# Re-timing of the per-step projection schedule: K, Q and V units moved to new slots, a separate schedule for step 1, and matching moves of the layer-norm, context-turn and DMA-issue steps

A Trainium2 kernel in raw Bass, reviewed for correctness before it was run.

## The reference

~~~python
import numpy as np
import jax
import jax.numpy as jnp
def _softmax(x, axis=-1):
    return jax.nn.softmax(x, axis=axis)
def _gelu(x):
    return jax.nn.gelu(x, approximate=True)
def _silu(x):
    return jax.nn.silu(x)
def _sigmoid(x):
    return jax.nn.sigmoid(x)
def _layernorm(x, axis=-1, eps=1e-05):
    m = jnp.mean(x, axis=axis, keepdims=True)
    v = jnp.var(x, axis=axis, keepdims=True)
    return (x - m) / jnp.sqrt(v + eps)
def _scatter_add(tgt, idx, src, axis=0):
    return tgt.at[idx].add(src)
def _segment_sum(src, seg, n):
    return jax.ops.segment_sum(src, seg, n)
kernel_name = 'mk_flamingo_gated_d1_seqx_r2_9e9e82'
def setup_inputs(seed: int=0):
    np.random.seed(seed)
    _w = jnp.asarray
    def _rec_inputs():
        import jax
        import jax.numpy as jnp
        _rk = jax.random.key(seed)
        x = 7.22e-05 + 1 * jax.random.normal(jax.random.fold_in(_rk, 1), (32, 256, 512), jnp.float32)
        _lenS = 256 - jax.random.randint(jax.random.fold_in(_rk, 7), (32,), 0, max(1, 256 // 4) + 1, jnp.int32)
        _lenS2 = 256 - jax.random.randint(jax.random.fold_in(_rk, 8), (32,), 0, max(1, 256 // 4) + 1, jnp.int32)
        _ctx_1024P = jax.random.normal(jax.random.fold_in(_rk, 11), (32, 16, 512), jnp.float32)
        _ctx_1024c = jax.random.dirichlet(jax.random.fold_in(_rk, 511), 0.3 * jnp.ones((16,), jnp.float32), (32, 256))
        _ctx_1024t = jnp.einsum('bsk,bkd->bsd', _ctx_1024c, _ctx_1024P)
        _ctx_1024t = _ctx_1024t * jax.lax.rsqrt(jnp.mean(jnp.square(_ctx_1024t)) + 1e-12) * 0.953939
        ctx_1024 = 4.13588e-05 + 0.999923 * (_ctx_1024t + 0.3 * jax.random.normal(jax.random.fold_in(_rk, 611), (32, 256, 512), jnp.float32))
        _g = jax.random.normal(jax.random.fold_in(_rk, 9001), (2, 1), jnp.float32)
        _g = jnp.sign(_g) * jnp.maximum(jnp.abs(_g), 1.0) + (_g == 0) * 1.0
        g_xattn = _g[0]
        g_ffn = _g[1]
        return (x, ctx_1024, g_xattn, g_ffn)
    x, ctx_1024, g_xattn, g_ffn = _rec_inputs()
    def _L0_xattn_setup():
        import jax, jax.numpy as jnp
        import numpy as np
        D_MODEL = 512
        H = 16
        D_K = D_MODEL // H
        B = 4
        S = 1024
        key = jax.random.key(seed)
        ks = jax.random.split(key, 11)
        s = 1.0 / np.sqrt(D_MODEL)
        return {'q': jax.random.normal(ks[0], (B, S, D_MODEL), jnp.float32), 'k': jax.random.normal(ks[1], (B, S, D_MODEL), jnp.float32), 'v': jax.random.normal(ks[2], (B, S, D_MODEL), jnp.float32), 'w_q': jax.random.normal(ks[3], (D_MODEL, D_MODEL), jnp.float32) * s, 'b_q': jnp.zeros((D_MODEL,), jnp.float32), 'w_k': jax.random.normal(ks[4], (D_MODEL, D_MODEL), jnp.float32) * s, 'b_k': jnp.zeros((D_MODEL,), jnp.float32), 'w_v': jax.random.normal(ks[5], (D_MODEL, D_MODEL), jnp.float32) * s, 'b_v': jnp.zeros((D_MODEL,), jnp.float32), 'w_o': jax.random.normal(ks[6], (D_MODEL, D_MODEL), jnp.float32) * s, 'b_o': jnp.zeros((D_MODEL,), jnp.float32)}
    _L0_xattn_all = _L0_xattn_setup()
    _L0_xattn_in = {k: v for k, v in _L0_xattn_all.items() if k in ('w_q', 'b_q', 'w_k', 'b_k', 'w_v', 'b_v', 'w_o', 'b_o')}
    del _L0_xattn_all
    def _L0_ffn_setup():
        import jax, jax.numpy as jnp
        import numpy as np
        BLOCK_SIZE = 32
        FP6_E2M3_MAX = 7.5
        def _build_fp6_e2m3_grid():
            vals = set()
            for bits in range(64):
                s = bits >> 5 & 1
                e = bits >> 3 & 3
                m = bits & 7
                v = m / 8.0 if e == 0 else (1.0 + m / 8.0) * 2.0 ** (e - 1)
                vals.add(-v if s else v)
            return np.array(sorted(vals), dtype=np.float32)
        _GRID = jnp.asarray(_build_fp6_e2m3_grid())
        def _nearest_on_grid(x, grid):
            idx = jnp.clip(jnp.searchsorted(grid, x), 0, grid.shape[0] - 1)
            idx_lo = jnp.maximum(idx - 1, 0)
            v_hi = grid[idx]
            v_lo = grid[idx_lo]
            return jnp.where(jnp.abs(x - v_lo) <= jnp.abs(x - v_hi), v_lo, v_hi)
        def _mx_quantize(t, eps=1e-30):
            rows, K = t.shape
            blocks = t.reshape(rows, K // BLOCK_SIZE, BLOCK_SIZE)
            scales = jnp.maximum(jnp.max(jnp.abs(blocks), axis=-1) / FP6_E2M3_MAX, eps)
            q = _nearest_on_grid(blocks / scales[..., None], _GRID)
            return (q, scales)
        key = jax.random.key(seed)
        k1, k2, k3 = jax.random.split(key, 3)
        x = jax.random.normal(k1, (8, 4096, 512), dtype=jnp.float32)
        weight = jax.random.normal(k2, (512, 512), dtype=jnp.float32) * 0.02
        bias = jax.random.normal(k3, (512,), dtype=jnp.float32) * 0.02
        return {'x': x, 'weight': weight, 'bias': bias}
    _L0_ffn_all = _L0_ffn_setup()
    _L0_ffn_in = {k: v for k, v in _L0_ffn_all.items() if k in ('weight', 'bias')}
    del _L0_ffn_all
    return {'x': x, 'ctx_1024': ctx_1024, 'g_xattn': g_xattn, 'g_ffn': g_ffn, 'L0_xattn_w_q': _L0_xattn_in['w_q'], 'L0_xattn_b_q': _L0_xattn_in['b_q'], 'L0_xattn_w_k': _L0_xattn_in['w_k'], 'L0_xattn_b_k': _L0_xattn_in['b_k'], 'L0_xattn_w_v': _L0_xattn_in['w_v'], 'L0_xattn_b_v': _L0_xattn_in['b_v'], 'L0_xattn_w_o': _L0_xattn_in['w_o'], 'L0_xattn_b_o': _L0_xattn_in['b_o'], 'L0_ffn_weight': _L0_ffn_in['weight'], 'L0_ffn_bias': _L0_ffn_in['bias']}
def reference(x, ctx_1024, g_xattn, g_ffn, L0_xattn_w_q, L0_xattn_b_q, L0_xattn_w_k, L0_xattn_b_k, L0_xattn_w_v, L0_xattn_b_v, L0_xattn_w_o, L0_xattn_b_o, L0_ffn_weight, L0_ffn_bias):
    import jax
    import jax.numpy as jnp
    def _L0_xattn_ref(q, k, v, w_q, b_q, w_k, b_k, w_v, b_v, w_o, b_o):
        import jax, jax.numpy as jnp
        import numpy as np
        D_MODEL = 512
        H = 16
        D_K = D_MODEL // H
        B = 4
        S = 1024
        Bq, Sq, _ = q.shape
        query = q @ w_q.T + b_q
        key_ = k @ w_k.T + b_k
        value = v @ w_v.T + b_v
        query = query.reshape(Bq, Sq, H, D_K).transpose(0, 2, 1, 3)
        key_ = key_.reshape(Bq, Sq, H, D_K).transpose(0, 2, 1, 3)
        value = value.reshape(Bq, Sq, H, D_K).transpose(0, 2, 1, 3)
        scale = 1.0 / jnp.sqrt(jnp.asarray(D_K, query.dtype))
        scores = jnp.einsum('bhqd,bhkd->bhqk', query, key_) * scale
        causal = jnp.tril(jnp.ones((Sq, Sq), bool))
        scores = jnp.where(causal[None, None], scores, -jnp.inf)
        attn = jax.nn.softmax(scores, axis=-1)
        x = jnp.einsum('bhqk,bhkd->bhqd', attn, value)
        x = x.transpose(0, 2, 1, 3).reshape(Bq, Sq, H * D_K)
        return x @ w_o.T + b_o
    def _L0_ffn_ref(x, weight, bias):
        import jax, jax.numpy as jnp
        import numpy as np
        BLOCK_SIZE = 32
        FP6_E2M3_MAX = 7.5
        def _build_fp6_e2m3_grid():
            vals = set()
            for bits in range(64):
                s = bits >> 5 & 1
                e = bits >> 3 & 3
                m = bits & 7
                v = m / 8.0 if e == 0 else (1.0 + m / 8.0) * 2.0 ** (e - 1)
                vals.add(-v if s else v)
            return np.array(sorted(vals), dtype=np.float32)
        _GRID = jnp.asarray(_build_fp6_e2m3_grid())
        def _nearest_on_grid(x, grid):
            idx = jnp.clip(jnp.searchsorted(grid, x), 0, grid.shape[0] - 1)
            idx_lo = jnp.maximum(idx - 1, 0)
            v_hi = grid[idx]
            v_lo = grid[idx_lo]
            return jnp.where(jnp.abs(x - v_lo) <= jnp.abs(x - v_hi), v_lo, v_hi)
        def _mx_quantize(t, eps=1e-30):
            rows, K = t.shape
            blocks = t.reshape(rows, K // BLOCK_SIZE, BLOCK_SIZE)
            scales = jnp.maximum(jnp.max(jnp.abs(blocks), axis=-1) / FP6_E2M3_MAX, eps)
            q = _nearest_on_grid(blocks / scales[..., None], _GRID)
            return (q, scales)
        batch_shape = x.shape[:-1]
        in_features = x.shape[-1]
        x2 = x.astype(jnp.float32).reshape(-1, in_features)
        w2 = weight.astype(jnp.float32)
        xq, xs = _mx_quantize(x2)
        wq, ws = _mx_quantize(w2)
        xd = (xq * xs[..., None]).reshape(x2.shape)
        wd = (wq * ws[..., None]).reshape(w2.shape)
        out = xd @ wd.T + bias
        return out.reshape(*batch_shape, -1)
    x = x + jnp.tanh(g_xattn[0]) * _L0_xattn_ref(_layernorm(x, axis=-1), ctx_1024, ctx_1024, L0_xattn_w_q, L0_xattn_b_q, L0_xattn_w_k, L0_xattn_b_k, L0_xattn_w_v, L0_xattn_b_v, L0_xattn_w_o, L0_xattn_b_o)
    x = x + jnp.tanh(g_ffn[0]) * _L0_ffn_ref(_layernorm(x, axis=-1), L0_ffn_weight, L0_ffn_bias)
    return x
_drawn_inputs = setup_inputs
def setup_inputs(seed=0):
    import zlib
    import numpy as np
    out = dict(_drawn_inputs(seed))
    spreads = {'L0_xattn_b_q': (0.0, 0.428),
     'L0_xattn_b_k': (0.0, 0.8),
     'L0_xattn_b_v': (0.0, 0.1),
     'L0_xattn_b_o': (0.0, 0.1)}
    factors = {'L0_ffn_bias': 3.556}
    for name, (base, spread) in spreads.items():
        noise = np.random.default_rng([zlib.crc32(name.encode()), seed]).standard_normal(out[name].shape)
        drawn = base * np.exp(spread * noise) if base else spread * noise
        out[name] = jnp.asarray(drawn.astype(out[name].dtype))
    for name, factor in factors.items():
        out[name] = (out[name] * factor).astype(out[name].dtype)
    return out
~~~

## The kernel before

This version passed the check below.

Parts that the change does not touch are left out, as marked.

~~~python
from contextlib import ExitStack
import concourse.bass as bass
from concourse import mybir
F32 = mybir.dt.float32
F32R = mybir.dt.float32r
BF16 = mybir.dt.bfloat16
F8 = mybir.dt.float8e4
ALU = mybir.AluOpType
ACT = mybir.ActivationFunctionType
AX = mybir.AxisListType
P = 128
HEADS = 16
LN_EPS = 1e-5
FP6_MAX = 7.5
SCALE_MIN = 1e-30
FP6_BLOCK = 32
MASKED = 1e37
GRID = 2.0 ** -6
TIE = 2.0 ** -20
SLOTS = HEADS
GROUP = 4
PT_LAG = 3
AV_HEADS = 2 * GROUP
AV_SLOTS = (11, 3)
AV_STEPS = (2, 3)
LAGS = {("q", 0): 1, ("q", 1): 2, ("k", 0): 1, ("k", 1): 1, ("v", 0): 1, ("v", 1): 1, ("o", 0): 3, ("o", 1): 3,
        ("f", 0): 4, ("f", 1): 4, ("dT", 0): 4, ("dT", 1): 4, ("xT", 0): 1, ("xT", 1): 1}
SLOT_WORK = ("q1 q1 q1", "dT0 q1 k0", "k0 k0 k0", "dT1", "f0 f0 f0", "f0 f1 f1", "f1 f1", "xT0 xT1 o0 o0", "o0 o0 o1",
             "o1 o1 o1", "q0 q0 q0", "q0", "v0 v0 v0 v0", "k1 k1 k1", "k1 v1 v1", "v1 v1")
LAST_O = ((1, ("dT", 0)), (4, ("dT", 1)), (4, ("o", 0)), (5, ("o", 1)), (9, ("f", 0)), (10, ("f", 1)))
BANKS = 4
WAKING = (12, 16)
PARTS = {"cT": 1, "xT": 1, "dT": 1, "q": 4, "k": 4, "v": 4, "o": 4, "f": 4}
WEIGHT_SLOTS = {"k": (1, (0, 0, 0, 0)), "q": (1, (4, 4, 4, 4)), "v": (1, (6, 9, 9, 9)), "o": (1, (10, 12, 12, 13)),
                "f": (1, (13, 14, 14, 14))}
BIAS_SLOT = 1
ADD_SLOT = 14
WSCALE_SLOT = 8
ROUND_SLOT = 11
STAGES = 5
XB_SLOTS = (5, 6)
LN1_SLOT = SLOTS - 2
XN_SLOTS = (1, 3)
QUAD = 32
TURN_SLOTS = (5, 6)
TURN_SLOTS_1 = (12, 13)
X_RING = 5
P_RING = 4
def fused_kernel(nc, x, ctx_in, g_xattn, g_ffn, w_q, b_q, w_k, b_k, w_v, b_v, w_o, b_o, w_f, b_f, out):
    B, S, D = x.shape
    T = S // P
    KC = D // P
    DK = D // HEADS
    NB = D // FP6_BLOCK
    NQ = P // QUAD
    SCALE = -float(DK) ** -0.5
    STEPS = B + STAGES - 1
    WEIGHTS = "kqvof"
    w_dram = dict(zip(WEIGHTS, (w_k, w_q, w_v, w_o, w_f)))
    STACK_DMAS = 3 * GROUP // 2
    assert T == 2 and GROUP * DK == P and KC * GROUP == HEADS
    def live(b):
        return not isinstance(b, int) or 0 <= b < B
    usual = [(s, (name[:-1], int(name[-1]))) for s in range(SLOTS) for name in SLOT_WORK[s].split()]
    assert all(sum(unit == u for _, u in usual) == PARTS[unit[0]] for unit in LAGS)
    work = {}
    for i in range(STEPS):
        if i == B + 2:
            for s, (kind, half) in LAST_O:
                work.setdefault((i, s), []).extend((kind, half, i - LAGS[kind, half], p) for p in range(PARTS[kind]))
        else:
            part_of = dict.fromkeys(LAGS, 0)
            for s, unit in usual:
                if live(i - LAGS[unit]):
                    work.setdefault((i, s), []).append((*unit, i - LAGS[unit], part_of[unit]))
                part_of[unit] += 1
    work[1, 0] = [("cT", half, 0, 0) for half in range(T)] + work.get((1, 0), [])
    taken = []
    for i in range(STEPS):
        for s in range(SLOTS):
            taken += [("av", r, i - AV_STEPS[r]) for r in range(2) if s == AV_SLOTS[r] and live(i - AV_STEPS[r])]
            taken += [(kind, half, b) for kind, half, b, part in work.get((i, s), ()) if part == 0]
            if (i, s) == (1, ADD_SLOT):
                taken.append(("bias", 0, 0))
    place_of = {who: n for n, who in enumerate(taken)}
    def at(i, n):
        return isinstance(i, int) and i == n
    def some(n):
        return not isinstance(n, int) or n > 0
    with ExitStack() as es:
        def sb(name, shape, dt=F32):
            return es.enter_context(nc.sbuf_tensor(name, shape, dt))
        def pb(name):
            return es.enter_context(nc.psum_tensor(name, [P, 512], F32))
        def sem(name):
            return es.enter_context(nc.semaphore(name))
        w_hi = {n: sb(f"w{n}_hi", [P, KC, D], F32R) for n in WEIGHTS}
        w_lo = {n: sb(f"w{n}_lo", [P, KC, D], F32R) for n in WEIGHTS}
        ident = sb("ident", [P, P])
        causal = sb("causal", [P, 2 * P], BF16)
        minus_half = sb("minus_half", [P, T])
        gates = sb("gates", [P, 2])
        gate = sb("gate", [P, 2])
        bias_q = sb("bias_q", [P, KC])
        bias_k = sb("bias_k", [P, KC])
        bias_v = sb("bias_v", [P, KC])
# ... lines 107 to 121 left out
        k_lo = sb("k_lo", [P, 2, S], F32R)
        q_stack = sb("q_stack", [3 * DK, HEADS, S], F32R)
        k_stack = sb("k_stack", [3 * DK, HEADS, S], F32R)
        vs = sb("vs", [P, 2, T, D])
        all_probs = sb("all_probs", [P, P_RING + AV_HEADS, 3 * P])
        probs = all_probs[:, :P_RING, :]
        probsT = all_probs[:, P_RING:, :]
        neg_max = sb("neg_max", [P, 2, T, HEADS])
        den = sb("den", [P, 2, T, HEADS])
        rden = sb("rden", [P, 2, T, HEADS])
        oT_hi = sb("oT_hi", [P, KC, S], F32R)
        oT_lo = sb("oT_lo", [P, KC, S], F32R)
# ... lines 134 to 189 left out
        hi_ok = {k: sem(f"{k}_hi_ok") for k in ("xT", "cT", "dT", "q", "k", "oT")}
        left = {k: sem(f"{k}_left") for k in ("xT", "cT", "dT", "q", "k", "v", "o", "f")}
        s_done = sem("s_done")
        max_ok = sem("max_ok")
        p_ok = sem("p_ok")
        rden_ok = sem("rden_ok")
# ... lines 196 to 209 left out
        def batch_of(t, b):
            return t[bass.ds(b, 1), :, :].rearrange("o (t p) d -> p (o t) d", p=P)
        def wide(a, n):
            return a.unsqueeze(2).to_broadcast([P, a.shape[1], n])
        def blocks(a):
            return a.rearrange("p (n w) -> p n w", w=FP6_BLOCK)
        def column(b):
            return b.rearrange("(c p) -> p c", p=P)
        def across(b):
            return b.partition_broadcast(P)
        def for_steps(step):
            for i in range(STEPS):
                step(i, i)
        def weight_chunks(i, slot):
            for n, w in enumerate(WEIGHTS):
                for c, its_slot in enumerate(WEIGHT_SLOTS[w][1]):
                    if at(i, WEIGHT_SLOTS[w][0]) and slot == its_slot:
                        yield KC * n + c, w, c
        def place(ph, lag):
            return (ph - lag) % X_RING
        def side(ph, lag):
            return (ph - lag) % 2
        def transposed_head(i, s):
            lag = 2 if s >= PT_LAG else 3
            return lag, i - lag, (s - PT_LAG) % SLOTS
        def turn_slots(b):
            return TURN_SLOTS_1 if b == 1 else TURN_SLOTS if b > 1 else ()
        def finished(i, s, ago=1):
            n = SLOTS * i + s - ago
            for kind, half, b, part in work.get((n // SLOTS, n % SLOTS), ()):
                if part == PARTS[kind] - 1:
                    yield kind, half, b
        def bank_of(kind, half, b):
            return proj[place_of[kind, half, b] % BANKS]
        def bank_before(kind, half, b):
            n = place_of[kind, half, b] - BANKS
            return taken[n] if n >= 0 else None
        block = es.enter_context(nc.Block())
        @block.sync
        def _(sp):
            def load_weight(w):
                for n, arrived in enumerate(raw_in[w]):
                    cols = slice(n * D // 2, (n + 1) * D // 2)
                    sp.dma_start(raw[w][:, :, cols],
                                 w_dram[w][:, cols].rearrange("(c p) d -> p c d", p=P)).then_inc(arrived, 16)
            def load_first():
                sp.dma_start(c_rows, batch_of(ctx_in, 0)).then_inc(c_in, 16)
                load_weight("k")
                sp.dma_start(xs[:, 0, :, :], batch_of(x, 0)).then_inc(x_in, 16)
                load_weight("q")
                for t, src in ((gates[:, 0:1], g_xattn), (gates[:, 1:2], g_ffn)):
                    sp.dma_start(t, across(src)).then_inc(small_in, 16)
                for t, src in ((bias_q, b_q), (bias_k, b_k), (bias_v, b_v)):
                    sp.dma_start(t[:, :], column(src), allow_slow_non_contiguous=True).then_inc(small_in, 16)
                load_weight("v")
                for n, arrived in enumerate(raw_in["f"]):
                    sp.dma_start(raw["f"][:, 2 * n:2 * n + 2, :],
                                 w_f[n * S:(n + 1) * S, :].rearrange("(c p) d -> p c d", p=P)).then_inc(arrived, 16)
                for t, src in ((add_o, b_o), (add_f, b_f)):
                    sp.dma_start(t[:, :], across(src)).then_inc(added_in, 16)
                sp.wait_ge(wT_done, KC * (WEIGHTS.index("q") + 1))
                load_weight("o")
            def context(b):
                for g in range(NQ):
                    sp.dma_start(c_quads[g * QUAD:(g + 1) * QUAD, :, :],
                                 ctx_in[b, :, g * P:(g + 1) * P].rearrange("(n l) d -> l n d", l=QUAD)).then_inc(
                                     c_in, 16)
            def stack(kind, b, pair):
                dst, sources = (q_stack, (q_hi, q_lo, q_hi)) if kind == "q" else (k_stack, (k_hi, k_hi, k_lo))
                for j in range(GROUP):
                    for r, src in enumerate(sources):
                        h = 2 * GROUP * pair + j
                        sp.dma_start(dst[r * DK:(r + 1) * DK, h:h + GROUP + 1:GROUP, :].bitcast(F32),
                                     src[j * DK:(j + 1) * DK, :, :].bitcast(F32)).then_inc(
                                         stacked[kind][pair][j // 2], 16)
            def step(i, ph):
                if live(i - 2):
                    if some(n := HEADS * (i - 2)):
                        sp.wait_ge(max_ok, n)
                    sp.wait_ge(left["k"], 2 * (i - 2) + 2)
                    stack("k", i - 2, 1)
                if at(i, 0):
                    load_first()
                elif live(i):
                    if i == 1:
                        sp.wait_ge(done["cT"], 2)
                    else:
                        sp.wait_ge(turned, 2 * (i - 1))
                    context(i)
                    if i == 1:
                        sp.wait_ge(xn_ok, 2)
                    elif 1 < i < X_RING:
                        sp.wait_ge(wT_done, KC * len(WEIGHTS))
                    elif i >= X_RING:
                        sp.wait_ge(out_moved, 16 * T * (i - X_RING + 1))
                    sp.dma_start(xs[:, place(ph, 0), :, :], batch_of(x, i)).then_inc(x_in, 16)
                if live(i - 2):
                    sp.wait_ge(left["q"], 2 * (i - 2) + 2)
                    stack("q", i - 2, 1)
                if live(i - 4):
                    for half in range(T):
                        sp.wait_ge(left["f"], 2 * (i - 4) + half + 1)
                        sp.dma_start(out[i - 4, half * P:(half + 1) * P, :], xs[:, place(ph, 4), half, :]).then_inc(
                            out_moved, 16)
                b = i - 1
                if live(b):
                    if some(b):
                        sp.wait_ge(max_ok, HEADS * (b - 1) + HEADS // 2)
                    else:
                        sp.wait_ge(left["k"], 2 * b + 1)
                    stack("k", b, 0)
                    sp.wait_ge(left["q"], 2 * b + 1)
                    stack("q", b, 0)
            for_steps(step)
            sp.wait_ge(out_moved, 16 * T * B)
        @block.gpsimd
        def _(pool):
            nc.gpsimd.memset(ident[:, :], 0.0).then_inc(consts, 1)
            nc.gpsimd.memset(causal[:, :], 0.0).then_inc(consts, 1)
            nc.gpsimd.memset(minus_half[:, :], -0.5).then_inc(consts, 1)
            pool.wait_ge(consts, 3)
            nc.gpsimd.affine_select(out=ident[:, :], in_=ident[:, :], compare_op=ALU.not_equal, fill=1.0, base=0,
                                    pattern=[[-1, P]], channel_multiplier=1).then_inc(ident_ok, 1)
            nc.gpsimd.affine_select(out=causal[:, P:], in_=causal[:, P:], compare_op=ALU.is_ge, fill=MASKED, base=0,
                                    pattern=[[-1, P]], channel_multiplier=1).then_inc(ident_ok, 1)
            def divide(b, h, sd):
                pool.wait_ge(rden_ok, HEADS * b + h + 1)
                for t, cols in enumerate((slice(0, P), slice(P, 3 * P))):
                    p = probs[:, h % P_RING, cols]
                    last = nc.gpsimd.tensor_tensor(p, p, rden[:, sd, t, h:h + 1].to_broadcast([P, (1 + t) * P]),
                                                   ALU.mult)
                last.then_inc(div_ok, 1)
            def deviation(b, t):
                pool.wait_ge(va2, 2 * b + t + 1)
                nc.gpsimd.tensor_tensor(rstd2[:, t:t + 1], var2[:, t:t + 1], minus_half[:, t:t + 1],
                                        ALU.pow).then_inc(rs2, 1)
            def deviation_in(b):
                pool.wait_ge(va1, b + 1)
                nc.gpsimd.tensor_tensor(rstd1[:, :], var1[:, :], minus_half[:, :], ALU.pow).then_inc(rs1, 1)
# ... lines 349 to 356 left out
                nc.gpsimd.tensor_tensor(blocks(yz[:, t, :]), blocks(y8[:, t, :]),
                                        wide(blk_up[:, t * NB:(t + 1) * NB], FP6_BLOCK),
                                        ALU.mult).then_inc(xd_ok, 1)
            def with_bias(b, t):
                pool.wait_ge(y_ok, 2 * b + t + 1)
                x1 = xs[:, b % X_RING, t, :]
                nc.gpsimd.tensor_tensor(x1, x1, add_f[:, :], ALU.add).then_inc(xf_ok, 1)
            def context_lo(b, t):
                pool.wait_ge(hi_ok["cT"], 2 * b + t + 1)
                tok = slice(t * P, (t + 1) * P)
                nc.gpsimd.tensor_tensor(cT_lo[:, b % 2, :, tok], cols[:, t, :, :], cT_hi[:, b % 2, :, tok].bitcast(F32),
                                        ALU.subtract).then_inc(left["cT"], 1)
            def step(i, ph):
                if at(i, 1):
                    pool.wait_ge(wscale_ok, 4)
                    nc.gpsimd.tensor_tensor(blocks(wf_rows), blocks(wf_rows), wide(wblk_inv, FP6_BLOCK),
                                            ALU.mult).then_inc(wz_ok, 1)
                    pool.wait_ge(w8_ok, 1)
                    nc.gpsimd.tensor_tensor(blocks(wf_rows), blocks(w8_rows), wide(wblk_up, FP6_BLOCK),
                                            ALU.mult).then_inc(wd_ok, 1)
                for s in range(SLOTS):
                    for t, turn_slot in enumerate(turn_slots(i)):
                        if s == turn_slot + 2 and live(i):
                            context_lo(i, t)
                    lag, h = (2, s - 1) if s else (3, SLOTS - 1)
                    if live(i - lag):
                        divide(i - lag, h, side(ph, lag))
                    if at(i, 2) and s == XB_SLOTS[0]:
                        pool.wait_ge(add_ok, 2)
                    if s in XB_SLOTS and live(i - 2):
                        pool.wait_ge(xn_ok, 2 * (i - 2) + 2)
                        xb = xs[:, place(ph, 2), XB_SLOTS.index(s), :]
                        nc.gpsimd.tensor_tensor(xb, xb, add_o[:, :], ALU.add).then_inc(xb_ok, 1)
                    if i == 0 and s == LN1_SLOT + 1:
                        deviation_in(0)
                    if s == 0 and i > 1 and live(i - 1):
                        deviation_in(i - 1)
                    for ago, stage in ((1, deviation), (4, scaled), (7, dequantised), (8, with_bias)):
                        for kind, half, of in finished(i, s, ago):
                            if kind == "o":
                                stage(of, half)
            for_steps(step)
        @block.tensor
        def _(pe):
            pe.wait_ge(ident_ok, 1)
            for _ in range(WAKING[0]):
                nc.tensor.transpose(proj[BANKS - 1][:, 0:P], ident[:, :], ident[:, :])
            def three(out, a_hi, a_lo, b_hi, b_lo, chunks=range(KC)):
                for c in chunks:
                    nc.tensor.matmul(out, a_hi(c), b_hi(c), start=c == 0, stop=False)
                    nc.tensor.matmul(out, a_hi(c), b_lo(c), start=False, stop=False)
                    last = nc.tensor.matmul(out, a_lo(c), b_hi(c), start=False, stop=c == KC - 1)
                return last
            def free_bank(kind, half, b):
                before = bank_before(kind, half, b)
                if before and before[0] == "av":
                    pe.wait_ge(olo_ok, 2 * before[2] + before[1] + 1)
                elif before and before[0] == "bias":
                    pe.wait_ge(add_ok, 1)
                elif before:
                    pe.wait_ge(left[before[0]], 2 * before[2] + before[1] + 1)
            def transpose_weight(u, w, c):
                if u == 0:
                    for _ in range(WAKING[1]):
                        nc.tensor.transpose(proj[BANKS - 1][:, 0:P], ident[:, :], ident[:, :])
                if w == "f" and c == 0:
                    pe.wait_ge(wd_ok, 1)
                elif w in "kv" and c == 0:
                    for arrived in raw_in[w]:
                        pe.wait_ge(arrived, 16)
                elif w in "qo" and c % 2 == 0:
                    pe.wait_ge(raw_in[w][c // 2], 16)
                if u >= len(weight_ps):
                    pe.wait_ge(wlo_ok, u - len(weight_ps) + 1)
                cols = slice(c, D, KC) if w in "kv" else slice(c * P, (c + 1) * P)
                for m in range(KC):
                    last = nc.tensor.transpose(weight_ps[u % len(weight_ps)][:, m * P:(m + 1) * P],
                                               raw[w][:, m, cols], ident[:, :])
                last.then_inc(wT_done, 1)
            def bias_through_o():
                pe.wait_ge(bv_lo_ok, 1)
                pe.wait_ge(wlo_ok, KC * (WEIGHTS.index("o") + 1))
                free_bank("bias", 0, 0)
                three(bank_of("bias", 0, 0)[:, :], lambda c: oT_hi[:, c, 0:P], lambda c: oT_lo[:, c, 0:P],
                      lambda c: w_hi["o"][:, c, :], lambda c: w_lo["o"][:, c, :]).then_inc(addo_done, 1)
            def scores(b, h):
                n = HEADS * b + h
                bank = s_ps[h % 2]
                if h % 8 in (0, 2):
                    pe.wait_ge(stacked["q"][h // 8][h % 8 // 2], STACK_DMAS * 16 * (b + 1))
                    pe.wait_ge(stacked["k"][h // 8][h % 8 // 2], STACK_DMAS * 16 * (b + 1))
                if some(n - 1):
                    pe.wait_ge(max_ok, n - 1)
                nc.tensor.matmul(bank[:, P:3 * P], q_stack[:, h, P:S], k_stack[:, h, :], start=True, stop=True)
                nc.tensor.matmul(bank[:, 0:P], q_stack[:, h, 0:P], k_stack[:, h, 0:P], start=True,
                                 stop=True).then_inc(s_done, 1)
            def transpose_probs(b, h):
                pe.wait_ge(div_ok, HEADS * b + h + 1)
                if some(n := 8 * b + h // 2):
                    pe.wait_ge(pT_odd if h % 2 else pT_even, n)
                for m in range(3):
                    last = nc.tensor.transpose(pT_ps[h % 2][:, m * P:(m + 1) * P],
                                               probs[:, h % P_RING, m * P:(m + 1) * P], ident[:, :])
                last.then_inc(pT_done, 1)
            def weigh_values(b, r, sd):
                pe.wait_ge(pT_even, 8 * b + 4 * r + 4)
                pe.wait_ge(pT_odd, 8 * b + 4 * r + 4)
                pe.wait_ge(left["v"], 2 * b + 2)
                free_bank("av", r, b)
                bank = bank_of("av", r, b)
# ... lines 467 to 475 left out
                last.then_inc(av_done, 1)
            def unit(kind, half, b, part):
                bank = bank_of(kind, half, b)
                if part == 0:
                    free_bank(kind, half, b)
                if part == 0 and at(b, 0) and kind in WEIGHTS:
                    pe.wait_ge(wlo_ok, KC * (WEIGHTS.index(kind) + 1))
                tok = slice(half * P, (half + 1) * P)
                if kind in ("xT", "cT", "dT"):
# ... lines 485 to 487 left out
                    elif kind == "cT":
                        pe.wait_ge(c_in, 16)
                    else:
                        pe.wait_ge(xd_ok, 2 * b + half + 1)
                    for c in range(KC):
                        cols = slice(c, D, KC) if kind == "cT" else slice(c * P, (c + 1) * P)
                        last = nc.tensor.transpose(bank[:, c * P:(c + 1) * P], src[:, half, cols], ident[:, :])
                elif kind in ("q", "k"):
                    m = part // 2
                    hi, lo, src = (aT_hi, aT_lo, "xT") if kind == "q" else (cT_hi[:, b % 2], cT_lo[:, b % 2], "cT")
                    if part == 0:
                        pe.wait_ge(left[src], 2 * b + 2)
                    cols = slice((2 * half + m) * P, (2 * half + m + 1) * P)
                    last = three(bank[:, m * S:(m + 1) * S],
                                 lambda c: w_hi[kind][:, c, cols], lambda c: w_lo[kind][:, c, cols],
                                 lambda c: hi[:, c, :], lambda c: lo[:, c, :],
                                 range(part % 2 * KC // 2, (part % 2 + 1) * KC // 2))
                else:
                    hi, lo, src = {"v": (cT_hi[:, b % 2], cT_lo[:, b % 2], "cT"), "o": (oT_hi, oT_lo, None),
                                   "f": (aT_hi, aT_lo, "dT")}[kind]
                    if part == 0 and kind == "o":
                        pe.wait_ge(olo_ok, 2 * b + 2)
                    elif part == 0:
                        pe.wait_ge(left[src], 2 * b + half + 1)
                    last = three(bank[:, :], lambda c: hi[:, c, tok], lambda c: lo[:, c, tok],
                                 lambda c: w_hi[kind][:, c, :], lambda c: w_lo[kind][:, c, :], (part,))
                if part == PARTS[kind] - 1:
                    last.then_inc(done[kind], 1)
            def step(i, ph):
                if at(i, 2):
                    pe.wait_ge(wlo_ok, len(WEIGHTS) * KC)
                    pe.wait_ge(add_ok, 1)
                for s in range(SLOTS):
                    if live(i - 2):
                        scores(i - 2, s)
                    for r in range(2):
                        if s == AV_SLOTS[r] and live(i - AV_STEPS[r]):
                            weigh_values(i - AV_STEPS[r], r, side(ph, AV_STEPS[r]))
                    lag, b, h = transposed_head(i, s)
                    if live(b):
                        transpose_probs(b, h)
                    for kind, half, of, part in work.get((i, s), ()):
                        unit(kind, half, of, part)
                    for chunk in weight_chunks(i, s):
                        transpose_weight(*chunk)
# ... lines 533 to 536 left out
        def _(act):
# ... lines 538 to 547 left out
            def exponentials(b, h, sd):
                n = HEADS * b + h
                act.wait_ge(max_ok, n + 1)
                for t, cols in enumerate((slice(0, P), slice(P, 3 * P))):
                    last = nc.scalar.activation(probs[:, h % P_RING, cols], probs[:, h % P_RING, cols], ACT.Exp,
                                                scale=-1.0, bias=neg_max[:, sd, t, h:h + 1],
                                                accum_out=den[:, sd, t, h:h + 1])
                last.then_inc(p_ok, 1)
            def unit(kind, half, b):
                bank = bank_of(kind, half, b)
                if kind in ("o", "f"):
                    return
                act.wait_ge(done[kind], 2 * b + half + 1)
                if kind == "v":
                    if some(n := 2 * (b - 1)):
                        act.wait_ge(av_done, n)
                    nc.scalar.activation(vs[:, side(b, 0), half, :], bank[:, :], ACT.Copy).then_inc(left["v"], 1)
                elif kind in ("q", "k"):
                    if some(n := b + half):
# ... lines 567 to 573 left out
                else:
# ... lines 575 to 580 left out
                    else:
                        act.wait_ge(done["q"], 2 * (min(b + 2, B - 1) if isinstance(b, int) else b + 2) + 2)
                    nc.scalar.activation(dst[:, :, half * P:(half + 1) * P],
                                         bank[:, :].rearrange("p (c k) -> p c k", c=KC),
# ... lines 585 to 604 left out
            def step(i, ph):
                for s in range(SLOTS):
# ... lines 607 to 612 left out
                    if live(b) and h % 2:
                        act.wait_ge(pT_done, HEADS * b + h + 1)
                        if some(n := 2 * b + h // AV_HEADS):
                            act.wait_ge(av_done, n)
# ... lines 617 to 620 left out
                    for t, turn_slot in enumerate(turn_slots(i)):
                        if s == turn_slot + 1 and live(i):
                            context_hi(i, t)
                    for chunk in weight_chunks(i, s - 1):
# ... lines 625 to 636 left out
        def _(dve):
# ... lines 638 to 664 left out
            def maxima(b, h, sd):
                n = HEADS * b + h
                if some(n - P_RING + 1):
                    dve.wait_ge(pT_done, n - P_RING + 1)
                dve.compute_val(n + 1)
                dve.wait_ge(ident_ok, 2)
                dve.wait_ge(s_done, n + 1)
                for t, cols in enumerate((slice(0, P), slice(P, 3 * P))):
                    last = nc.vector.tensor_tensor_reduce(
                        probs[:, h % P_RING, cols], s_ps[h % 2][:, cols], causal[:, (1 - t) * P:], 1.0, MASKED,
                        ALU.add, ALU.min, neg_max[:, sd, t, h:h + 1])
                last.then_inc(max_ok, 1)
            def moments(n, tiles, src, stats, mom, var, st, mo, va):
                for t in tiles:
# ... lines 679 to 686 left out
                nc.vector.tensor_scalar(var[:, tiles[0]:tiles[-1] + 1], mom[:, tiles[0]:tiles[-1] + 1, 1], LN_EPS, None,
                                        ALU.add).then_inc(va, 1)
            def unit(kind, half, b):
                bank = bank_of(kind, half, b)
                x1 = xs[:, b % X_RING]
                if kind in ("q", "k"):
                    dve.wait_ge(hi_ok[kind], 2 * b + half + 1)
                    hi, lo, bias = (q_hi, q_lo, bias_q) if kind == "q" else (k_hi, k_lo, bias_k)
                    for m in range(2):
                        last = nc.vector.scalar_tensor_tensor(
                            lo[:, m, :], bank[:, m * S:(m + 1) * S], bias[:, 2 * half + m:2 * half + m + 1],
                            hi[:, m, :].bitcast(F32), ALU.add, ALU.subtract)
                    last.then_inc(left[kind], 1)
                elif kind == "o":
                    dve.wait_ge(done["o"], 2 * b + half + 1)
                    dve.wait_ge(xb_ok, 2 * b + half + 1)
                    nc.vector.tensor_tensor(x1[:, half, :], bank[:, :], x1[:, half, :], ALU.add).then_inc(left["o"], 1)
                    dve.wait_ge(left["o"], 2 * b + half + 1)
                    moments(2 * b + half + 1, (half,), x1, stats2, mom2, var2, st2, mo2, va2)
                elif kind == "f":
                    dve.wait_ge(done["f"], 2 * b + half + 1)
                    dve.wait_ge(xf_ok, 2 * b + half + 1)
                    nc.vector.tensor_tensor(x1[:, half, :], bank[:, :], x1[:, half, :], ALU.add).then_inc(left["f"], 1)
                elif kind != "v":
                    dve.wait_ge(hi_ok[kind], 2 * b + half + 1)
                    hi, lo = (cT_hi[:, 0], cT_lo[:, 0]) if kind == "cT" else (aT_hi, aT_lo)
                    tok = slice(half * P, (half + 1) * P)
                    nc.vector.tensor_tensor(lo[:, :, tok], bank[:, :].rearrange("p (c k) -> p c k", c=KC),
                                            hi[:, :, tok].bitcast(F32), ALU.subtract).then_inc(left[kind], 1)
            def reciprocals(b, h, sd):
                dve.wait_ge(p_ok, HEADS * b + h + 1)
                nc.vector.reciprocal(rden[:, sd, :, h], den[:, sd, :, h]).then_inc(rden_ok, 1)
            def output_lo(b, r):
# ... lines 720 to 724 left out
            def normalise(b, t):
                dve.wait_ge(rs2, 2 * b + t + 1)
                if some(b):
                    dve.wait_ge(done["dT"], 2 * b + t - 1)
                nc.vector.tensor_scalar(yz[:, t, :], xs[:, b % X_RING, t, :], mom2[:, t, 0:1], rstd2[:, t:t + 1],
# ... lines 730 to 741 left out
                nc.vector.tensor_scalar(blk_up[:, own], blk[:, own], 1.0 / GRID, None,
                                        ALU.mult).then_inc(inv_ok, 1)
            def moments_in(b):
                dve.wait_ge(x_in, 16 * (b + 1))
                moments(b + 1, (0, 1), xs[:, b % X_RING], stats1, mom1, var1, st1, mo1, va1)
            def turn(b, t):
                dve.wait_ge(c_in, 16 + 16 * NQ * b)
                if b > 1:
                    dve.wait_ge(left["cT"], 2 * (b - 1) + t + 1)
                nc.vector.transpose(cols[:, t, :, :].rearrange("p c (n l) -> p n c l", l=QUAD),
                                    c_quads[:, t * NQ:(t + 1) * NQ, :].rearrange("p n (e c) -> p n c e",
                                                                                c=KC)).then_inc(turned, 1)
            def normal_rows(b, t):
                dve.wait_ge(rs1, b + 1)
                if some(n := 2 * b):
                    dve.wait_ge(done["xT"], n)
                nc.vector.tensor_scalar(xn[:, t, :], xs[:, b % X_RING, t, :], mom1[:, t, 0:1], rstd1[:, t:t + 1],
                                        ALU.subtract, ALU.mult).then_inc(xn_ok, 1)
            def step(i, ph):
                for s in range(SLOTS):
                    if live(i - 2):
                        maxima(i - 2, s, side(ph, 2))
                    lag, h = (2, s - 1) if s else (3, SLOTS - 1)
                    if live(i - lag):
                        reciprocals(i - lag, h, side(ph, lag))
                    for kind, half, of in finished(i, s):
                        unit(kind, half, of)
                    lag, b, h = transposed_head(i, s)
                    if live(b) and h % 2 == 0:
                        dve.wait_ge(pT_done, HEADS * b + h + 1)
                        if some(n := 2 * b + h // AV_HEADS):
                            dve.wait_ge(av_done, n)
                        nc.vector.tensor_copy(probsT[:, h % AV_HEADS, :], pT_ps[0][:, 0:3 * P]).then_inc(pT_even, 1)
                    if s in XN_SLOTS and i > 1 and live(i - 1):
                        normal_rows(i - 1, XN_SLOTS.index(s))
                    for r in range(2):
                        if s == AV_SLOTS[r] + 1 and live(i - AV_STEPS[r]):
                            output_lo(i - AV_STEPS[r], r)
                    for ago, stage in ((4, scales), (3, block_maxima), (2, normalise)):
                        for kind, half, of in finished(i, s, ago):
                            if kind == "o":
                                stage(of, half)
                    for t, turn_slot in enumerate(turn_slots(i)):
                        if s == turn_slot and live(i):
                            turn(i, t)
                    for chunk in weight_chunks(i, s - 1):
                        weight_lo(*chunk)
                    if at(i, 1) and s == ADD_SLOT - 1:
                        bias_v_lo()
                    if at(i, 1) and s == WSCALE_SLOT:
                        weight_scales()
                    if at(i, 1) and s == ADD_SLOT + 1:
                        added()
                    if s == LN1_SLOT and i > 1 and live(i):
                        moments_in(i)
                    if i == 1 and s == 1:
                        moments_in(0)
                        for t in range(T):
                            normal_rows(0, t)
                    if i == 1 and s == SLOTS - 1:
                        moments_in(1)
            for_steps(step)
_INS = ["x", "ctx_1024", "g_xattn", "g_ffn", "L0_xattn_w_q", "L0_xattn_b_q", "L0_xattn_w_k", "L0_xattn_b_k",
        "L0_xattn_w_v", "L0_xattn_b_v", "L0_xattn_w_o", "L0_xattn_b_o", "L0_ffn_weight", "L0_ffn_bias"]
def kernel(**inputs):
    import numpy as _np
    import concourse.bacc as _bacc
    from concourse import mybir as _mybir
# ... lines 810 to 812 left out
    for name in _INS:
        a = _np.ascontiguousarray(inputs[name])
        arrays[f"in_{name}"] = a
        args.append(nc.dram_tensor(f"in_{name}", a.shape, _mybir.dt.from_np(a.dtype), kind="ExternalInput").ap())
    out = nc.dram_tensor("out", inputs["x"].shape, F32, kind="ExternalOutput").ap()
    fused_kernel(nc, *args, out)
    r = _run(nc, [arrays], core_ids=[0])
    return r.results[0]["out"]
~~~

## The change

The change moves the `k0` projection to slots 10-11, just after the output projection, and puts `q0`, `v0` and `k1` behind it. The second half of V moves into the next step (`("v", 1): 2`), in the slots that `k0` used to take. Step 1 gets its own table, `SLOT_WORK_1`, so that the pipeline can start while the weights are still being transposed. Layer-norm deviation, row normalisation and context turning move earlier, and the sync queue issues the next context and x loads ahead of the K stacking, so that their latency is hidden.

~~~diff
--- before.py
+++ after.py
@@ -22,12 +22,13 @@
 PT_LAG = 3
 AV_HEADS = 2 * GROUP
 AV_SLOTS = (11, 3)
 AV_STEPS = (2, 3)
-LAGS = {("q", 0): 1, ("q", 1): 2, ("k", 0): 1, ("k", 1): 1, ("v", 0): 1, ("v", 1): 1, ("o", 0): 3, ("o", 1): 3,
+LAGS = {("q", 0): 1, ("q", 1): 2, ("k", 0): 1, ("k", 1): 1, ("v", 0): 1, ("v", 1): 2, ("o", 0): 3, ("o", 1): 3,
         ("f", 0): 4, ("f", 1): 4, ("dT", 0): 4, ("dT", 1): 4, ("xT", 0): 1, ("xT", 1): 1}
-SLOT_WORK = ("q1 q1 q1", "dT0 q1 k0", "k0 k0 k0", "dT1", "f0 f0 f0", "f0 f1 f1", "f1 f1", "xT0 xT1 o0 o0", "o0 o0 o1",
-             "o1 o1 o1", "q0 q0 q0", "q0", "v0 v0 v0 v0", "k1 k1 k1", "k1 v1 v1", "v1 v1")
+SLOT_WORK = ("q1 q1 q1", "dT0 q1 v1", "v1 v1 v1", "dT1", "f0 f0 f0", "f0 f1 f1", "f1 f1", "xT0 xT1 o0 o0", "o0 o0 o1",
+             "o1 o1 o1", "k0 k0 k0", "k0", "q0 q0 q0 q0", "v0 v0 v0", "v0 k1 k1", "k1 k1")
+SLOT_WORK_1 = ("", "k0 k0 k0", "k0", "", "", "xT0", "xT1", "", "", "q0", "q0 q0 q0", "v0", "v0 v0 v0", "k1 k1 k1", "k1", "")
 LAST_O = ((1, ("dT", 0)), (4, ("dT", 1)), (4, ("o", 0)), (5, ("o", 1)), (9, ("f", 0)), (10, ("f", 1)))
 BANKS = 4
 WAKING = (12, 16)
 PARTS = {"cT": 1, "xT": 1, "dT": 1, "q": 4, "k": 4, "v": 4, "o": 4, "f": 4}
@@ -39,11 +40,11 @@
 ROUND_SLOT = 11
 STAGES = 5
 XB_SLOTS = (5, 6)
 LN1_SLOT = SLOTS - 2
-XN_SLOTS = (1, 3)
+XN_SLOT = 1
 QUAD = 32
-TURN_SLOTS = (5, 6)
+TURN_SLOTS = (3, 5)
 TURN_SLOTS_1 = (12, 13)
 X_RING = 5
 P_RING = 4
 def fused_kernel(nc, x, ctx_in, g_xattn, g_ffn, w_q, b_q, w_k, b_k, w_v, b_v, w_o, b_o, w_f, b_f, out):
@@ -60,18 +61,19 @@
     STACK_DMAS = 3 * GROUP // 2
     assert T == 2 and GROUP * DK == P and KC * GROUP == HEADS
     def live(b):
         return not isinstance(b, int) or 0 <= b < B
-    usual = [(s, (name[:-1], int(name[-1]))) for s in range(SLOTS) for name in SLOT_WORK[s].split()]
-    assert all(sum(unit == u for _, u in usual) == PARTS[unit[0]] for unit in LAGS)
+    def units_of(slot_work):
+        return [(s, (name[:-1], int(name[-1]))) for s, names in enumerate(slot_work) for name in names.split()]
+    assert all(sum(unit == u for _, u in units_of(SLOT_WORK)) == PARTS[unit[0]] for unit in LAGS)
     work = {}
     for i in range(STEPS):
         if i == B + 2:
             for s, (kind, half) in LAST_O:
                 work.setdefault((i, s), []).extend((kind, half, i - LAGS[kind, half], p) for p in range(PARTS[kind]))
         else:
             part_of = dict.fromkeys(LAGS, 0)
-            for s, unit in usual:
+            for s, unit in units_of(SLOT_WORK_1 if i == 1 else SLOT_WORK):
                 if live(i - LAGS[unit]):
                     work.setdefault((i, s), []).append((*unit, i - LAGS[unit], part_of[unit]))
                 part_of[unit] += 1
     work[1, 0] = [("cT", half, 0, 0) for half in range(T)] + work.get((1, 0), [])
@@ -282,13 +284,8 @@
                         sp.dma_start(dst[r * DK:(r + 1) * DK, h:h + GROUP + 1:GROUP, :].bitcast(F32),
                                      src[j * DK:(j + 1) * DK, :, :].bitcast(F32)).then_inc(
                                          stacked[kind][pair][j // 2], 16)
             def step(i, ph):
-                if live(i - 2):
-                    if some(n := HEADS * (i - 2)):
-                        sp.wait_ge(max_ok, n)
-                    sp.wait_ge(left["k"], 2 * (i - 2) + 2)
-                    stack("k", i - 2, 1)
                 if at(i, 0):
                     load_first()
                 elif live(i):
                     if i == 1:
@@ -302,8 +299,13 @@
                         sp.wait_ge(wT_done, KC * len(WEIGHTS))
                     elif i >= X_RING:
                         sp.wait_ge(out_moved, 16 * T * (i - X_RING + 1))
                     sp.dma_start(xs[:, place(ph, 0), :, :], batch_of(x, i)).then_inc(x_in, 16)
+                if live(i - 2):
+                    if some(n := HEADS * (i - 2)):
+                        sp.wait_ge(max_ok, n)
+                    sp.wait_ge(left["k"], 2 * (i - 2) + 2)
+                    stack("k", i - 2, 1)
                 if live(i - 2):
                     sp.wait_ge(left["q"], 2 * (i - 2) + 2)
                     stack("q", i - 2, 1)
                 if live(i - 4):
@@ -386,12 +388,12 @@
                     if s in XB_SLOTS and live(i - 2):
                         pool.wait_ge(xn_ok, 2 * (i - 2) + 2)
                         xb = xs[:, place(ph, 2), XB_SLOTS.index(s), :]
                         nc.gpsimd.tensor_tensor(xb, xb, add_o[:, :], ALU.add).then_inc(xb_ok, 1)
-                    if i == 0 and s == LN1_SLOT + 1:
-                        deviation_in(0)
-                    if s == 0 and i > 1 and live(i - 1):
-                        deviation_in(i - 1)
+                    if s == LN1_SLOT + 1 and i != 1 and live(i):
+                        deviation_in(i)
+                    if i == 2 and s == 0:
+                        deviation_in(1)
                     for ago, stage in ((1, deviation), (4, scaled), (7, dequantised), (8, with_bias)):
                         for kind, half, of in finished(i, s, ago):
                             if kind == "o":
                                 stage(of, half)
@@ -771,10 +773,11 @@
                         dve.wait_ge(pT_done, HEADS * b + h + 1)
                         if some(n := 2 * b + h // AV_HEADS):
                             dve.wait_ge(av_done, n)
                         nc.vector.tensor_copy(probsT[:, h % AV_HEADS, :], pT_ps[0][:, 0:3 * P]).then_inc(pT_even, 1)
-                    if s in XN_SLOTS and i > 1 and live(i - 1):
-                        normal_rows(i - 1, XN_SLOTS.index(s))
+                    if s == XN_SLOT and i > 1 and live(i - 1):
+                        for t in range(T):
+                            normal_rows(i - 1, t)
                     for r in range(2):
                         if s == AV_SLOTS[r] + 1 and live(i - AV_STEPS[r]):
                             output_lo(i - AV_STEPS[r], r)
                     for ago, stage in ((4, scales), (3, block_maxima), (2, normalise)):
~~~

## The check

The check is the build for the chip, then a run in the instruction-level simulator with its race detector on. The run must end, and the outputs must be finite and agree with the reference within bounds. The ways it can end:

A. it passes
B. a data race: two accesses to the same memory (SBUF, PSUM or DRAM) that nothing orders, a PSUM bank conflict among them
C. a semaphore race: a wait that different increments can meet, or an increment or clear that is not ordered with a wait and can change what the wait sees
D. deadlock or hang: instructions wait on each other for ever, whether the build finds the cycle, the simulator stops, or the run times out
E. NaN or inf turns up in an output or on the way
F. wrong values: finite, but they differ from the reference by more than the check allows
G. a read of memory that was never written or still holds another tile's data, or an access out of bounds
H. the build refuses the kernel: no space, an operand or instruction that the hardware rules do not allow, or a check of the builder such as low-precision accumulation
I. the chip stops the program with an error

## The review, before the run

**Bank rotation.** A steady step takes banks in the order q1, dT0, v1, av1, dT1, f0, f1, xT0, xT1, o0, o1, k0, av0, q0, v0, k1. With `BANKS = 4`, each unit's predecessor is evacuated in an earlier slot. For example, v1 follows v0 (ACT slot 15) and k1 follows k0 (DVE slot 12). Safe.

**v1 at lag 2.** `left["v"]` still rises in the order v0(b), v1(b), v0(b+1). `weigh_values(b, 0)` waits for `2 * b + 2` at step b+2 slot 11, and v1 has left by slot 3. `vs` reuse waits on `av_done >= 2*(b-1)`, which is met. Safe.

**cT double buffer.** v1(b-2) reads `cT_hi[b%2]` at step b slots 1-2. ACT copies v1 out at slot 3 after waiting on `done["v"]`. `context_hi(b, 0)` follows at slot 4 in ACT order, and `context_lo` follows through `hi_ok["cT"]`. Safe.

**Layer norm.** `deviation_in(i)` at slot 15 waits on `va1`, which comes from `moments_in(i)` at slot 14. That is after `normal_rows(i-1)` at slot 1, so `rstd1` is not overwritten early. Batches 0 and 1 are handled once each. Safe.

**Step 1.** Weights k, q and v reach `wlo_ok` 4, 8 and 12 by DVE slots 1, 5 and 10. Units k0, q0 and v0 start at slots 1, 9 and 11. The bias bank follows xT1. No cycle found.

**End steps.** At step 33 q1 and v1 of batch 31 are live. Step 34 uses `LAST_O`, which needs neither. Safe.

**x_in.** The load of batch i no longer follows `max_ok >= 16*(i-2)`, so it can be issued before `moments_in(i-1)` has passed its wait. One queue issues both loads. Batch 2 was already this loose in the passing version. Minor suspicion.

**Stacking K, pair 0: least trust.** The unchanged SP code reads

`if some(b): sp.wait_ge(max_ok, HEADS * (b - 1) + HEADS // 2)`
`else: sp.wait_ge(left["k"], 2 * b + 1)`
`stack("k", b, 0)`

For b >= 1 nothing here waits for k0(b) itself. The wait protects the old contents of `k_stack` heads 0-7. It covered the source only through DVE order. Before the change, k0(b) finished on PE at step b+1 slot 2 and DVE wrote `k_lo` at slot 3. `maxima(b-1, 7)`, which brings `max_ok` to 16(b-1)+8, came later at slot 7.

Now k0(b) runs at slots 10-11. ACT writes `k_hi` and DVE writes `k_lo` at slot 12, yet `max_ok` still reaches the count at slot 7.

Take b = 1, step 2. SP's earlier waits are `turned >= 2`, `wT_done >= 20`, `left["k"] >= 2` (k1 of batch 0) and `left["q"] >= 2` (q1 of batch 0, slot 2). Then `max_ok >= 8` arrives at slot 7. Twelve DMAs start reading `k_hi` and `k_lo`, which still hold k1(0). The needed `left["k"] >= 3` comes only at slot 12.

In the other direction, ACT's k0(1) write should wait only for the pair-1 stack of batch 0. Those lines are not shown, but the shown guard `n := b + half` fits that reading. The pair-0 stack of batch 1 is first awaited by k1(1) or `scores(1, 0)`. The DVE write of `k_lo` follows `hi_ok` alone.

So the DMA reads and the engine writes of the same bytes are unordered. The Trainium skill's page "DMA: Bandwidth & Descriptors" makes the completion semaphore the ordering a kernel author has. If the detector missed this, heads 0-7 would score against the previous batch's second half of K, giving finite wrong values. The q path still has its own `left["q"] >= 2 * b + 1`.

Fix: wait for `left["k"] >= 2 * b + 1` for every b, in addition to `max_ok`.

A 3%, B 83%, C 4%, D 3%, E 0.5%, F 5%, G 0.5%, H 0.5%, I 0.5%.
Forecast: B

## The result

The version failed with a data race.

~~~text
RaceCondition: Single-core race (core 0)
WRITE(k_hi) without proper synchronization with prior op READ(k_hi) that updates k_stacked0_0 to 128, but this WRITE only waited on k_stacked0_0 >= 96. The prior op is SDMA packets on HWDGE queue of SP (qSPDynamicHW) engines 0,1,2,3,4,5,6,7,8,9,10,11,12,13,14,15 (#78 on engine 0).
Prior Instruction I-140 :  SP DMACopy out=[dt.float32@k_stack_set+131072:[[4096, 32], [1024, 2], [1, 256]]] in=[dt.float32@k_hi_set:[[512, 32], [256, 2], [1, 256]]] queue=qSPDynamicHW mode=Copy oob_is_err=True cce_op=AluOpType.bypass single_packet=False ant_dge_precooked=False  update:S[k_stacked0_0]+=16
Current Instruction I-17281 : ACT Activation wait:S[k_stacked1_1]>=96 out=[dt.float32r@k_hi_set:[[512, 128], [1, 256]]] in=[dt.float32@proj1_set:[[512, 128], [1, 256]], dt.float32@bias_k_set:[[4, 128], [1, 1]], 1, 0] func=ActivationFunctionType.Identity 
~~~

## The repair

A later version passed the same check. Against the failing version:

~~~diff
--- before.py
+++ after.py
@@ -311,20 +311,19 @@
                 if live(i - 4):
                     for half in range(T):
                         sp.wait_ge(left["f"], 2 * (i - 4) + half + 1)
                         sp.dma_start(out[i - 4, half * P:(half + 1) * P, :], xs[:, place(ph, 4), half, :]).then_inc(
                             out_moved, 16)
                 b = i - 1
                 if live(b):
                     if some(b):
                         sp.wait_ge(max_ok, HEADS * (b - 1) + HEADS // 2)
-                    else:
-                        sp.wait_ge(left["k"], 2 * b + 1)
+                    sp.wait_ge(left["k"], 2 * b + 1)
                     stack("k", b, 0)
                     sp.wait_ge(left["q"], 2 * b + 1)
                     stack("q", b, 0)
             for_steps(step)
             sp.wait_ge(out_moved, 16 * T * B)
         @block.gpsimd
         def _(pool):
             nc.gpsimd.memset(ident[:, :], 0.0).then_inc(consts, 1)
             nc.gpsimd.memset(causal[:, :], 0.0).then_inc(consts, 1)
~~~

## Why

**The fault.** SP stacks the first half of K for batch b = i - 1 behind these lines:

`if some(b): sp.wait_ge(max_ok, HEADS * (b - 1) + HEADS // 2)`
`else: sp.wait_ge(left["k"], 2 * b + 1)`

For b of 1 or more, nothing names `left["k"]` for k0(b), the unit that produces `k_hi` and `k_lo`. The `max_ok` wait says only that the scores of heads 0 to 7 of the previous batch have been read. That frees the destination in `k_stack`.

In the old table k0 ended at slot 2 of step b + 1. DVE wrote `k_lo` at slot 3, after waiting on `hi_ok["k"]`. The `max_ok` count came from `maxima(b - 1, 7)` at slot 7 on the same in-order engine, so it also implied that the source was ready. The new `SLOT_WORK` puts k0 at slots 10 and 11 ("k0 k0 k0", "k0"), and DVE finishes it at slot 12. The count still arrives at slot 7 and no longer implies the source.

**The message, counted out.** `STACK_DMAS` is 3 * 4 // 2 = 6, so each batch adds 6 * 16 = 96 to `k_stacked0_0`. A value of 128 is 96 + 32, the second DMA of batch 1. That is j = 0, r = 1: the output offset 131072 is 32 rows of 16 * 256 = 4096 elements, and for r = 1 the K source is `k_hi`.

The ACT instruction uses bias column 0 and the first 256 columns of `proj1`, so it is half 0, m = 0. Counting `taken`:
- Step 1 takes places 0 to 8: cT0, cT1, k0, xT0, xT1, q0, v0, k1, bias.
- Step 2 takes q1 as 9, v1 as 10, xT0 as 11, xT1 as 12 and k0(1) as 13. 13 % 4 = 1 is `proj1`.

So the writer is k0(1). Its own wait, `k_stacked1_1` >= 96, counts the j = 2 and j = 3 copies of batch 0's pair-1 stack. What it knows of `k_stacked0_0` is 96, the j = 0 and j = 1 copies of batch 0's pair-0 stack. Batch 1's pair-0 DMAs were issued ahead of it and nothing makes it wait for them.

The message lists the read as prior and the write as current. In program terms this order is backwards: the DMA was meant to copy what k0(1) writes. It copied what `k_hi` held before, which is k1(0).

**The repair.** Dropping the `else` makes SP wait for `left["k"]` >= 2b + 1 for every b, besides `max_ok`. For b = 1 that is 3: k0(0), k1(0), k0(1). DVE increments it after its last `k_lo` write, and that follows `hi_ok["k"]`, so both sources are complete when the DMAs start. This cures the fault, since it restores the missing producer-to-copy order and does not merely hide the pair from the detector. For b = 0 the wait is the same as before. The whole repair is this one change, and the version with it passed.

The kept `max_ok` wait still guards the old contents of `k_stack`. By DVE order the new wait seems to imply it under this table; a version without it was not run. The v1 lag, the turn slots, the layer-norm moves and the earlier context loads have no part in the reported race.

**Not settled.** Why the detector named the DMA that reaches 128 and not the one before it, which also reads `k_hi`, is not shown. By the same arithmetic batches 2 and up are exposed too, but the run stopped at batch 1. The final output of the failing version was not compared.

## On a chip

It would do harm on a chip: the DMAs may start once `max_ok` reaches its count, well before k0(b) is projected, so heads 0 to 7 can be scored against stale or mixed K and give finite wrong values with no error required. This rests on the code's waits and on the Trainium skill's page "Trainium Architecture — The Big Picture", which says the engines run in parallel and synchronise only through semaphores; no chip run is shown.

## The review in hindsight

The review forecast B and named the lines at fault, and with them the buffer and the batch that the tool's message then pointed to. The deciding step was to ask what the unchanged SP wait had implied under the old table: "It covered the source only through DVE order." It then put numbers to both sides, slot 3 against slot 7 before, and slot 12 against slot 7 after.

Its batch 1 walk-through matches the message: `max_ok >= 8` releases the DMAs, and `left["k"] >= 3` is the missing count. Its guess that the ACT write waits only for batch 0's pair-1 stack, made from the guard `n := b + half`, is borne out by `k_stacked1_1`>=96 in the tool text. The proposed fix is the one that passed.

The x_in remark was left as a minor suspicion without being worked out. The passing repair leaves that code as it was, so it did not matter.

## What to carry to other kernels

When work moves to other slots, list every unchanged wait elsewhere that held only because of the old order, above all a wait on one semaphore that also stood for another through an engine's program order. For each DMA that copies a buffer, look for one wait that frees the destination and one that names the producer of the source, and check both counts on a later trip: here the copy of K pair 0 named its producer only for b = 0. A branch that picks one wait or the other by trip deserves the first look.
